# A change to a kernel

A Trainium2 kernel in raw Bass. Each change is traced through the code before it is run; then its result is given, and at the end why.

## The inputs

From the reference program:

~~~python
kernel_name = 'mk_sandwich_d1_jaxref_r4_8b419f'
~~~

The reference program's inputs, by name, type and shape:

~~~text
L0_attn_x: float32 [1, 4096, 256]
L0_attn_norm_g: float32 [256]
L0_attn_norm_b: float32 [256]
L0_attn_in_proj_w: float32 [1024, 256]
L0_attn_conv_w: float32 [512, 4]
L0_attn_conv_b: float32 [512]
L0_attn_x_proj_w: float32 [48, 512]
L0_attn_dt_proj_w: float32 [512, 16]
L0_attn_dt_proj_b: float32 [512]
L0_attn_log_A: float32 [512, 16]
L0_attn_Dp: float32 [512]
L0_attn_out_proj_w: float32 [256, 512]
L0_ffn_Wq: float32 [256, 256]
L0_ffn_bq: float32 [256]
L0_ffn_Wk: float32 [256, 256]
L0_ffn_bk: float32 [256]
L0_ffn_Wv: float32 [256, 256]
L0_ffn_bv: float32 [256]
L0_ffn_Wo: float32 [256, 256]
L0_ffn_bo: float32 [256]
L0_ffn_gW: float32 [256, 8]
L0_ffn_gb: float32 [8]
L0_ffn_W1: float32 [8, 256, 512]
L0_ffn_b1: float32 [8, 512]
L0_ffn_W2: float32 [8, 512, 256]
L0_ffn_b2: float32 [8, 256]
L0_ffn_ln1_g: float32 [256]
L0_ffn_ln1_b: float32 [256]
L0_ffn_ln2_g: float32 [256]
L0_ffn_ln2_b: float32 [256]
~~~

## The kernel

This version passes the check below. Parts that the changes do not touch are left out, as marked.

~~~python
from contextlib import ExitStack
import numpy as np
import concourse.bass as bass
from concourse import mybir
F32 = mybir.dt.float32
BF16 = mybir.dt.bfloat16
ALU = mybir.AluOpType
ACT = mybir.ActivationFunctionType
X = mybir.AxisListType.X
P = 128
T = 4096
D = 256
KT = D // P
CH = 512
NCH = T // CH
TT = CH // P
# ... lines 17 to 19 left out
R = 16
# ... lines 21 to 23 left out
HD = D // H
NE = 8
# ... lines 26 to 32 left out
NB = H * NCH
NT = T // P
UNITS = NT // 2
class Scratch:
    def __init__(self, nc):
        self.x1 = nc.dram_tensor("x1_scratch", (T, D), F32).ap()
        self.src = nc.dram_tensor("src_scratch", (T, D), F32).ap()
# ... lines 40 to 42 left out
        self.attn = nc.dram_tensor("attn_scratch", (T, D), F32).ap()
def settled(engine, sem, value):
    engine.wait_ge(sem, value)
def inverse_deviations(nc, pool, sems, n, mv, powers, met):
    _, var_ready, rstd_ready, rstd, eps_added = sems
    settled(pool, *met)
    pool.wait_ge(var_ready, n)
    nc.gpsimd.tensor_tensor(rstd[:, :], mv[:, :, 1], powers[:, 0, :], ALU.add).then_inc(eps_added, 1)
    settled(pool, *met)
    pool.wait_ge(eps_added, n)
    nc.gpsimd.tensor_tensor(rstd[:, :], rstd[:, :], powers[:, 1, :], ALU.pow).then_inc(rstd_ready, 1)
def layernorm(nc, dve, src, dst, stats, mv, sems, n, done, value):
    stats_done, var_ready, rstd_ready, rstd, _ = sems
    for t in range(TT):
        last = nc.vector.bn_stats(stats[:, t, :], src(t))
    last.then_inc(stats_done, 1)
    dve.wait_ge(stats_done, n)
    nc.vector.memset(rstd[:, 0:1], 0.0)
    for t in range(TT):
        last = nc.vector.bn_aggr(mv[:, t, :], stats[:, t, :])
    last.then_inc(var_ready, 1)
    dve.wait_ge(rstd_ready, n)
    for t in range(TT):
        last = nc.vector.tensor_scalar(dst(t), src(t), mv[:, t, 0:1], rstd[:, t:t + 1], ALU.subtract, ALU.mult)
    last.then_inc(done, 1)
    dve.wait_ge(done, value)
def token_rows(dram, chunk):
    rows = dram[chunk * CH:(chunk + 1) * CH, :] if type(chunk) is int else dram[bass.ds(chunk * CH, CH), :]
    return rows.rearrange("(t p) d -> p t d", p=P)
def mamba_stage(nc, a, scr):
    ctx, stage = ExitStack(), "mamba"
    with ctx:
        def sb(name, shape, dt=F32):
            return ctx.enter_context(nc.sbuf_tensor(f"{stage}_{name}", shape, dt))
        def sem(name):
            return ctx.enter_context(nc.semaphore(f"{stage}_{name}"))
        ident = sb("ident", [P, P])
        w_in = sb("w_in", [P, KT, 2 * DI])
# ... lines 81 to 83 left out
        w_qkv = sb("w_qkv", [P, KT, 3, D])
# ... lines 85 to 87 left out
        d_skip = sb("d_skip", [P, CT])
        a_neg = sb("a_neg", [P, CT, NS])
        norm_g = sb("norm_g", [P, KT])
        norm_b = sb("norm_b", [P, KT])
        qk_b = sb("qk_b", [P, 4])
        bv_rows = sb("bv_rows", [P, D])
        conv_diag = sb("conv_diag", [P, CT, TAPS, P])
# ... lines 95 to 102 stand in the diff
        xc = sb("xc", [P, CT, CH])
        xp = sb("xp", [XP, CH])
        xp_parts = sb("xp_parts", [P, SPLITS, CH], BF16)
        soft = sb("soft", [P, CT, CH])
        delta = sb("delta", [P, CT, CH])
        dx = sb("dx", [P, CT, CH])
        dA = sb("dA", [P, 2, CT, CH])
# ... lines 110 to 114 left out
        x1c = sb("x1c", [P, TT, D])
        srcc = sb("srcc", [P, TT, D])
        vc = sb("vc", [P, TT, D])
# ... lines 118 to 121 left out
        stats = sb("stats", [P, TT, 6])
        mv = sb("mv", [P, TT, 2])
        rstd = sb("rstd", [P, TT])
        powers = sb("powers", [P, 2, TT])
        table_warm = sb("table_warm", [P, 1])
        bank = ctx.enter_context(nc.psum_tensor("m_bank", [P, 8, CH], F32))
        (weights_in, x_in, consts_zero, consts_set, signs, diags, xm_ready, xmT_ps, xmT_ready, inproj_ps, halo_done,
         xs_ready, zs_ready, conv_ps, xc_ready, xp_ps, xp_ready, parts_ready, dt_ps, abs_done, exp_done,
         soft_ready, delta_ready, dx_ready, bc_ps, dA_ready, c_ready, dBx_ready, scan_done, carry_done,
         hc_ready, y_added, yg_ready, mo_ps, src_ready, srcT_ps, srcT_ready, qk_ps, qk_biased, qk_hi,
         qk_rest, qk_mid, qk_parts_ready, v_ps, v_ready, stored, xn0_ready, mo_ready,
         mo_normal, x1_ready, stats_done, var_ready, rstd_ready, eps_added) = [sem(n) for n in (
             "weights_in x_in consts_zero consts_set signs diags xm_ready xmT_ps xmT_ready inproj_ps halo_done "
             "xs_ready zs_ready conv_ps xc_ready xp_ps xp_ready parts_ready dt_ps abs_done exp_done "
             "soft_ready delta_ready dx_ready bc_ps dA_ready c_ready dBx_ready scan_done carry_done "
             "hc_ready y_added yg_ready mo_ps src_ready srcT_ps srcT_ready qk_ps qk_biased qk_hi "
             "qk_rest qk_mid qk_parts_ready v_ps v_ready stored xn0_ready mo_ready "
             "mo_normal x1_ready stats_done var_ready rstd_ready eps_added").split()]
        STORES = 3 + 2 * SPLITS * 2
        ln_sems = stats_done, var_ready, rstd_ready, rstd, eps_added
        block = ctx.enter_context(nc.Block())
        loads = [
# ... lines 144 to 159 left out
            (bv_rows[:, :], a["bv"].rearrange("(o d) -> o d", o=1).broadcast_to((P, D))),
        ]
        met = weights_in, 16 * len(loads)
        @block.sync
        def _(sp):
            sp.dma_start(xin[:, 0, :, :], token_rows(a["x"], 0)).then_inc(x_in, 16)
            for dst, src in loads:
                sp.dma_start(dst, src).then_inc(weights_in, 16)
            sp.wait_ge(x_in, 16)
            sp.dma_start(xin[:, 1, :, :], token_rows(a["x"], 1)).then_inc(x_in, 16)
            with sp.Fori(0, NCH) as c:
                settled(sp, *met)
                sp.wait_ge(src_ready, c + 1)
                settled(sp, *met)
                sp.wait_ge(x_in, 16 * (c + 2))
                sp.dma_start(xin[:, bass.ds(c % 2, 1), :, :].rearrange("p o t d -> p (o t) d"),
                             token_rows(a["x"], (c + 2) % NCH)).then_inc(x_in, 16)
# ... lines 177 to 183 stand in the diff
                for n in range(SPLITS):
                    for i, dram in ((0, scr.q), (1, scr.k)):
                        for j in range(2):
                            sp.dma_start(dram[n, j * P:(j + 1) * P, bass.ds(c * CH, CH)],
                                         qk_parts[:, n, 2 * i + j, :]).then_inc(stored, 16)
            sp.wait_ge(x_in, 16 * (NCH + 2))
            sp.wait_ge(stored, 16 * (STORES * NCH + 1))
        @block.gpsimd
        def _(pool):
# ... lines 193 to 201 left out
            nc.gpsimd.memset(powers[:, 0, :], EPS).then_inc(consts_set, 1)
            nc.gpsimd.memset(powers[:, 1, :], -0.5).then_inc(consts_set, 1)
            pool.wait_ge(consts_set, 5)
            pool.sem_inc(hc_ready, 2)
            pool.sem_inc(y_added, 2)
            pool.sem_inc(scan_done, 2 * CT)
# ... lines 208 to 217 stand in the diff
                        pool.wait_ge(c_ready, u + 2)
                        pool.wait_ge(scan_done, (u + 3) * CT)
                        pool.wait_ge(y_added, u + 1)
                        nc.gpsimd.tensor_tensor(hc[:, half, :, :], hs[:, half, :, :],
# ... lines 222 to 228 stand in the diff
            nc.vector.memset(xs[:, :, :], 0.0).then_inc(diags, 1)
            dve.wait_ge(weights_in, 16 * len(loads))
            for ct in range(CT):
                for k in range(TAPS):
                    nc.vector.tensor_scalar(conv_diag[:, ct, k, :], ident[:, :], conv_w[:, ct, k:k + 1], None,
                                            ALU.mult).then_inc(diags, 1)
                nc.vector.tensor_scalar(skip_diag[:, ct, :], ident[:, :], d_skip[:, ct:ct + 1], None,
                                        ALU.mult).then_inc(diags, 1)
# ... lines 237 to 252 stand in the diff
                nc.vector.tensor_copy(xp_parts[0:XP, 0, :], xp[:, :]).then_inc(xp_ready, 1)
                dve.wait_ge(xp_ready, 4 * c + 2)
                nc.vector.tensor_tensor(qk[0:XP, 0, :], xp[:, :], xp_parts[0:XP, 0, :], ALU.subtract).then_inc(xp_ready, 1)
                dve.wait_ge(xp_ready, 4 * c + 3)
                nc.vector.tensor_copy(xp_parts[0:XP, 1, :], qk[0:XP, 0, :]).then_inc(xp_ready, 1)
                dve.wait_ge(xp_ready, 4 * c + 4)
                nc.vector.tensor_tensor(xp_parts[0:XP, 2, :], qk[0:XP, 0, :], xp_parts[0:XP, 1, :],
                                        ALU.subtract).then_inc(parts_ready, 1)
                dve.wait_ge(soft_ready, c + 1)
                nc.vector.tensor_tensor(delta[:, :, :], delta[:, :, :], soft[:, :, :], ALU.add).then_inc(delta_ready, 1)
                dve.wait_ge(delta_ready, c + 1)
                nc.vector.tensor_tensor(dx[:, :, :], delta[:, :, :], xc[:, :, :], ALU.mult).then_inc(dx_ready, 1)
                settled(dve, *met)
                dve.wait_ge(dx_ready, c + 1)
                with dve.Fori(0, NS // 2) as s2:
                    for half in range(2):
                        u = c * NS + s2 * 2 + half
                        own_carry = bass.ds(s2 * 2 + half, 1)
                        dve.wait_ge(bc_ps, u + 1)
                        nc.vector.tensor_tensor(dBx[:, :, :], dx[:, :, :], bank[:, 4 + half:5 + half, :].broadcast_to((P, CT, CH)),
                                                ALU.mult).then_inc(dBx_ready, 1)
# ... lines 274 to 276 left out
                        for ct in range(CT):
                            nc.vector.tensor_tensor_scan(hs[:, half, ct, :], dA[:, half, ct, :], dBx[:, ct, :],
                                                         carry[:, own_carry, ct], ALU.mult, ALU.add).then_inc(scan_done, 1)
                        dve.wait_ge(scan_done, (u + 3) * CT)
                        nc.vector.tensor_scalar(carry[:, own_carry, :].rearrange("p o c -> p (o c)"),
                                                hs[:, half, :, CH - 1], 1.0, None, ALU.mult).then_inc(carry_done, 1)
                dve.wait_ge(carry_done, NS * (c + 1))
# ... lines 284 to 301 stand in the diff
                                        ALU.subtract).then_inc(qk_parts_ready, 1)
                dve.wait_ge(qk_parts_ready, c + 1)
        @block.scalar
        def _(act):
            act.wait_ge(weights_in, 16 * len(loads))
            nc.scalar.activation(a_neg[:, :, :], a_neg[:, :, :], ACT.Exp).then_inc(signs, 1)
            act.wait_ge(diags, CT * (TAPS + 1) + 2)
            with act.Fori(0, NCH) as c:
                act.wait_ge(xmT_ps, c + 1)
                for k in range(KT):
# ... lines 312 to 331 left out
                with act.Fori(0, NS // 2) as s2:
                    for half in range(2):
                        u = c * NS + s2 * 2 + half
                        act.wait_ge(scan_done, (u + 1) * CT)
                        for ct in range(CT):
                            nc.scalar.activation(dA[:, half, ct, :], delta[:, ct, :], ACT.Exp,
                                                 scale=a_neg[:, ct, bass.ds(s2 * 2 + half, 1)]).then_inc(dA_ready, 1)
                        act.wait_ge(bc_ps, u + 1)
                        act.wait_ge(hc_ready, u + 1)
                        nc.scalar.activation(c_rows[:, half, :], bank[:, 6 + half, :], ACT.Copy).then_inc(c_ready, 1)
                act.wait_ge(srcT_ps, c + 1)
                nc.scalar.activation(srcT[:, :, :], bank[:, 0:KT, :], ACT.Copy).then_inc(srcT_ready, 1)
# ... lines 344 to 352 left out
        def _(pe):
            pe.wait_ge(diags, CT * (TAPS + 1) + 2)
            with pe.Fori(0, NCH) as c:
                def transposed(src, done):
                    for k in range(KT):
                        for t in range(TT):
                            last = nc.tensor.transpose(bank[:, k, t * P:(t + 1) * P], src[:, t, k * P:(k + 1) * P],
                                                       ident[:, :])
                    last.then_inc(done, 1)
                pe.wait_ge(xm_ready, c + 1)
# ... lines 363 to 368 stand in the diff
                                                start=k == 0, stop=k == KT - 1)
                    last.then_inc(inproj_ps, 1)
                for j in range(CT):
                    pe.wait_ge(xs_ready, CT * c + j + 1)
                    for k in range(TAPS):
                        last = nc.tensor.matmul(bank[:, 2 + j, :], conv_diag[:, j, k, :], xs[:, j, k:k + CH],
                                                start=k == 0, stop=k == TAPS - 1)
# ... lines 376 to 386 left out
                def state_rows(s, half):
                    for i in range(2):
                        for n in range(SPLITS):
                            last = nc.tensor.matmul(
                                bank[:, 4 + 2 * i + half, :],
                                select[:, bass.ds(i * NS + s, 1), :].rearrange("r o p -> r (o p)"), xp_parts[:, n, :],
                                start=n == 0, stop=n == SPLITS - 1)
                    last.then_inc(bc_ps, 1)
                def add_state(u, half):
                    pe.wait_ge(hc_ready, u + 3)
                    for ct in range(CT):
                        last = nc.tensor.matmul(bank[:, ct, :], ident[:, :], hc[:, half, ct, :],
                                                start=False, stop=True, skip_group_check=True)
                    last.then_inc(y_added, 1)
                for half in range(2):
                    state_rows(half, half)
# ... lines 403 to 406 left out
                with pe.Fori(0, NS // 2 - 1) as s2:
                    for half in range(2):
                        u = c * NS + s2 * 2 + half
                        pe.wait_ge(dBx_ready, u + 2)
                        pe.wait_ge(c_ready, u + 2)
                        state_rows(s2 * 2 + half + 2, half)
                        add_state(u, half)
                for half in range(2):
                    add_state(c * NS + NS - 2 + half, half)
# ... lines 416 to 422 left out
                pe.wait_ge(src_ready, c + 1)
                transposed(srcc, srcT_ps)
                pe.wait_ge(srcT_ready, c + 1)
                for i, b in enumerate((2, 3, 6, 7)):
                    for k in range(KT):
                        last = nc.tensor.matmul(bank[:, b, :], w_qkv[:, k, i // 2, (i % 2) * P:(i % 2 + 1) * P],
                                                srcT[:, k, :], start=k == 0, stop=k == KT - 1)
                    last.then_inc(qk_ps, 1)
                for t in range(TT):
                    for k in range(KT):
                        last = nc.tensor.matmul(bank[:, 4 + t // 2, (t % 2) * D:(t % 2 + 1) * D],
                                                srcT[:, k, t * P:(t + 1) * P], w_qkv[:, k, 2, :],
                                                start=k == 0, stop=k == KT - 1)
                last.then_inc(v_ps, 1)
MAX_JOBS = TT * NCH
EARLY = 12
PAIRS = UNITS // 2
NP = 4
def attention_stage(nc, a, scr):
    ctx, stage = ExitStack(), "attention"
    with ctx:
        def sb(name, shape, dt=F32):
            return ctx.enter_context(nc.sbuf_tensor(f"{stage}_{name}", shape, dt))
        def sem(name):
            return ctx.enter_context(nc.semaphore(f"{stage}_{name}"))
# ... lines 448 to 453 left out
        attn = sb("attn", [P, NT, D])
# ... lines 455 to 462 left out
        bank = ctx.enter_context(nc.psum_tensor(f"{stage}_bank", [P, 8, CH], F32))
        SCORES, MAXES, OUT, SMALL = 0, 4, 6, 7
        (zeroed, consts, q_in, v_in, heads_in, vh_ready, scored, exp_done, pv_done, max_scored, max_done, negated,
         parts_done, max_rows, rows_ready, oT_ready, summed, inverted, normal, early_moved, stored) = [sem(n) for n in (
             "zeroed consts q_in v_in heads_in vh_ready scored exp_done pv_done max_scored max_done negated "
             "parts_done max_rows rows_ready oT_ready summed inverted normal early_moved stored").split()]
        HEAD_LOADS = 2 * TERMS
        block = ctx.enter_context(nc.Block())
        def ring(b):
            return (b % (2 * NCH)) * CH
        def load_head(sp, h, half):
            rows = bass.ds(h * HD, HD)
            cols = slice(half * T, (half + 1) * T) if type(half) is int else bass.ds(half * T, T)
            for i, n in enumerate((0, 0, 0, 1, 1, 2)):
                sp.dma_start(qst[i * HD:(i + 1) * HD, cols], scr.q[n, rows, :]).then_inc(heads_in, 16)
            for i, n in ((0, 3), (3, 2), (5, 1)):
                for j in range(n):
                    sp.dma_start(kst[(i + j) * HD:(i + j + 1) * HD, cols], scr.k[j, rows, :]).then_inc(heads_in, 16)
        @block.sync
        def _(sp):
            sp.wait_ge(consts, 1)
            load_head(sp, 0, 0)
            sp.dma_start(vtok[:, :, :], scr.v.rearrange("(t p) d -> p t d", p=P)).then_inc(v_in, 16)
            sp.wait_ge(heads_in, 16 * HEAD_LOADS)
            load_head(sp, 1, 1)
            with sp.Fori(2, H) as h:
                sp.wait_ge(heads_in, 16 * HEAD_LOADS * h)
                settled(sp, consts, 1)
                sp.wait_ge(pv_done, NCH * (h - 1) * PAIRS)
# ... lines 492 to 494 left out
            sp.dma_start(scr.attn.rearrange("(t p) d -> p t d", p=P), attn[:, :, :]).then_inc(stored, 16)
            sp.wait_ge(stored, 16)
        @block.gpsimd
        def _(pool):
# ... lines 499 to 512 left out
            pool.sem_inc(summed, 1)
            nc.gpsimd.tensor_copy(vh[:, :, 0:HD], vtok[:, :, 0:HD]).then_inc(vh_ready, 1)
            with pool.Fori(1, H) as h:
                pool.wait_ge(pv_done, NCH * h * PAIRS)
                settled(pool, v_in, 16)
                nc.gpsimd.tensor_copy(vh[:, :, 0:HD], vtok[:, :, bass.ds(h * HD, HD)]).then_inc(vh_ready, 1)
        CONSTS = 3 + P // VW
        @block.scalar
        def _(act):
# ... lines 522 to 537 left out
            with act.Fori(1, NB) as b:
# ... lines 539 to 541 left out
        def _(dve):
            dve.wait_ge(consts, CONSTS)
            small = bank[:, SMALL, 0:TT * VW].rearrange("p (t w) -> p t w", w=VW)
            def scale_by_sums(b):
                dve.wait_ge(inverted, b + 1)
                tiles = slice(b % NCH * TT, b % NCH * TT + TT) if type(b) is int else bass.ds(b % NCH * TT, TT)
                head = slice(b // NCH * HD, b // NCH * HD + HD) if type(b) is int else bass.ds(b // NCH * HD, HD)
                nc.vector.tensor_tensor(attn[:, tiles, head], small[:, :, 0:HD],
                                        sums[:, :].rearrange("p (t o) -> p t o", o=1).broadcast_to((P, TT, HD)),
                                        ALU.mult).then_inc(normal, 1)
# ... lines 552 to 555 left out
            def take_maxima(b, n0, n1):
                for n in range(n0, n1):
                    dve.wait_ge(max_scored, b * MAX_JOBS + n + 1)
                    dst = mx_early if n < EARLY else mx
                    nc.vector.reduce_max(dst[:, n:n + 1], bank[:, MAXES + n % 2, :], X).then_inc(max_done, 1)
            def maxima(b, normal_of, early):
# ... lines 562 to 576 left out
                nc.vector.tensor_reduce(neg_max[:, :], mx[:, :].rearrange("p (t c) -> p t c", c=NCH), X, ALU.max, negate=True).then_inc(negated, 1)
# ... lines 578 to 595 left out
                cols = slice(ring(b), ring(b) + CH) if type(b) is int else bass.ds(ring(b), CH)
# ... lines 597 to 602 left out
            with dve.Fori(2, NB - 1) as b:
# ... lines 604 to 608 left out
        def _(pe):
            pe.wait_ge(consts, CONSTS)
            def columns(start, n):
                return slice(start, start + n) if type(start) is int else bass.ds(start, n)
            def score_product(b, u, i):
                if i == 0 and u >= 2:
                    pe.wait_ge(exp_done, b * UNITS + u - 1)
                last = nc.tensor.matmul(bank[:, SCORES + 2 * (u % 2) + i, :],
                                        kst[0:KR + SPLITS, columns(b // NCH % 2 * T + (2 * u + i) * P, P)],
# ... lines 618 to 620 left out
            def max_job(b, n, first=False):
                if not (first and n < 2):
                    pe.wait_ge(max_done, b * MAX_JOBS + n - 1)
                nc.tensor.matmul(bank[:, MAXES + n % 2, :],
                                 qst[0:KR, columns(ring(b) + n // NCH * P, P)],
                                 kst[0:KR, columns(b // NCH % 2 * T + n % NCH * CH, CH)],
# ... lines 627 to 646 left out
            def one_block(b, first, left):
# ... lines 648 to 651 left out
                if left > 1:
                    pe.wait_ge(heads_in, ((b + 2) // NCH + 1) * 16 * HEAD_LOADS)
# ... lines 654 to 657 left out
                for v in range(PAIRS):
# ... lines 659 to 664 left out
                    if v == 0:
                        pe.wait_ge(vh_ready, b // NCH + 1)
# ... lines 667 to 682 left out
            for n in range(8, EARLY):
                max_job(1, n)
            one_block(0, True, 2)
            with pe.Fori(1, NB - 2) as b:
                one_block(b, False, 2)
            one_block(NB - 2, False, 1)
# ... lines 689 to 694 stand in the diff
        def sb(name, shape, dt=F32):
            return ctx.enter_context(nc.sbuf_tensor(f"{stage}_{name}", shape, dt))
        def sem(name):
            return ctx.enter_context(nc.semaphore(f"{stage}_{name}"))
        w1 = sb("w1", [P, KT, NE, FF])
        w2 = sb("w2", [P, NE, FT, D])
        wo = sb("wo", [P, KT, D])
        gw = sb("gw", [P, KT, NE])
        b1 = sb("b1", [P, NE * FT])
        b2 = sb("b2", [NE, D])
        rows = {n: sb(n + "_rows", [P, D]) for n in ("bo", "ln1_g", "ln1_b", "ln2_g", "ln2_b")}
        gb_rows = sb("gb_rows", [P, NE])
        ident = sb("ident", [P, P])
        before = sb("before", [P, NE, NE])
        powers = sb("powers", [P, 2, TT])
        table_warm = sb("table_warm", [P, 1])
        at_in = sb("at_in", [P, TT, D])
        src_in = sb("src_in", [P, TT, D])
        x1_in = sb("x1_in", [P, TT, D])
        atT = sb("atT", [P, KT, CH])
        xa = sb("xa", [P, TT, D])
        xn = sb("xn", [P, TT, D])
        xaT = sb("xaT", [P, KT, CH])
        hT = sb("hT", [P, 2, FT, CH])
        acc = sb("acc", [P, TT, D])
        outc = sb("outc", [P, TT, D])
        logits = sb("logits", [P, TT, NE])
        gates = sb("gates", [P, TT, NE])
        top = sb("top", [P, TT])
        over = sb("over", [P, TT, NE, NE])
        ties = sb("ties", [P, TT, NE, NE])
        rank = sb("rank", [P, TT, NE])
        weights = sb("weights", [P, TT, NE])
        wT = sb("wT", [NE, CH])
        stats = sb("stats", [P, TT, 6])
        mv = sb("mv", [P, TT, 2])
        rstd = sb("rstd", [P, TT])
# ... lines 732 to 743 stand in the diff
            return a[name].rearrange("(o d) -> o d", o=1).broadcast_to((P, width))
        loads = [
            (wo[:, :, :], a["Wo"].rearrange("(k p) n -> p k n", p=P)),
            (gw[:, :, :], a["gW"].rearrange("(k p) n -> p k n", p=P)),
            (b1[:, :], a["b1"]),
            (b2[:, :], a["b2"]),
            (gb_rows[:, :], to_rows("gb", NE)),
            *[(r[:, :], to_rows(n, D)) for n, r in rows.items()],
            *[(w1[:, k, :, :], a["W1"][:, k * P:(k + 1) * P, :].rearrange("e p f -> p e f")) for k in range(KT)],
            *[(w2[:, e, :, :], a["W2"][e, :, :].rearrange("(f p) d -> p f d", p=P)) for e in range(NE)],
        ]
        met = weights_in, 16 * len(loads)
        @block.sync
        def _(sp):
            sp.dma_start(at_in[:, :, :], token_rows(scr.attn, 0)).then_inc(at_loaded, 16)
            sp.dma_start(src_in[:, :, :], token_rows(scr.src, 0)).then_inc(src_loaded, 16)
            sp.dma_start(x1_in[:, :, :], token_rows(scr.x1, 0)).then_inc(x1_loaded, 16)
# ... lines 761 to 779 stand in the diff
        def _(pool):
            nc.gpsimd.memset(ident[:, :], 0.0).then_inc(zeroed, 1)
            nc.gpsimd.memset(before[:, :, :], 1.0).then_inc(zeroed, 1)
            nc.gpsimd.memset(powers[:, 0, :], EPS).then_inc(zeroed, 1)
            nc.gpsimd.memset(powers[:, 1, :], -0.5).then_inc(zeroed, 1)
            pool.wait_ge(zeroed, 4)
            nc.gpsimd.affine_select(out=ident[:, :], in_=ident[:, :], compare_op=ALU.not_equal, fill=1.0,
                                    base=0, pattern=[[-1, P]], channel_multiplier=1).then_inc(consts, 1)
            nc.gpsimd.affine_select(out=before[:, :, :], in_=before[:, :, :], compare_op=ALU.is_gt, fill=0.0,
                                    base=0, pattern=[[1, NE], [-1, NE]], channel_multiplier=0).then_inc(consts, 1)
# ... lines 790 to 806 stand in the diff
                nc.scalar.activation(gates[:, :, :], logits[:, :, :], ACT.Exp).then_inc(exp_done, 1)
                for e in range(NE):
                    if e == 1:
                        act.wait_ge(wT_ps, c + 1)
                        nc.scalar.activation(wT[:, :], bank[0:NE, 7, :], ACT.Copy).then_inc(wT_ready, 1)
                    if e >= 2:
                        act.wait_ge(y_ps, c * NE + e - 1)
                    for f in range(FT):
# ... lines 815 to 820 stand in the diff
            dve.wait_ge(*met)
            def over_tiles(v):
# ... lines 823 to 839 stand in the diff
                nc.vector.tensor_tensor(logits[:, :, :], pl, over_tiles(gb_rows), ALU.add).then_inc(gate_steps, 1)
                dve.wait_ge(gate_steps, base + 1)
                nc.vector.reduce_max(top[:, :], logits[:, :, :], X).then_inc(gate_steps, 1)
                dve.wait_ge(gate_steps, base + 2)
                def per_token(v):
                    return v[:, :].rearrange("p (t o) -> p t o", o=1).broadcast_to((P, TT, NE))
# ... lines 846 to 851 left out
                nc.vector.tensor_tensor(gates[:, :, :], gates[:, :, :], per_token(top), ALU.mult).then_inc(gate_steps, 1)
                dve.wait_ge(gate_steps, base + 5)
                others = [gates[:, :, :].rearrange("p t (o j) -> p t o j", o=1).broadcast_to((P, TT, NE, NE))[:, t, :, :]
                          for t in range(TT)]
                own = [gates[:, :, :].rearrange("p t (e o) -> p t e o", o=1).broadcast_to((P, TT, NE, NE))[:, t, :, :]
# ... lines 857 to 862 left out
                for t in range(TT):
                    last = nc.vector.tensor_tensor(ties[:, t, :, :], ties[:, t, :, :], before[:, :, :], ALU.mult)
                last.then_inc(gate_steps, 1)
                dve.wait_ge(gate_steps, base + 7)
                nc.vector.tensor_tensor(over[:, :, :, :], over[:, :, :, :], ties[:, :, :, :], ALU.add).then_inc(gate_steps, 1)
                dve.wait_ge(gate_steps, base + 8)
                nc.vector.reduce_sum(rank[:, :, :], over[:, :, :, :], X).then_inc(gate_steps, 1)
                dve.wait_ge(gate_steps, base + 9)
# ... lines 871 to 878 stand in the diff
                    for t in range(TT):
                        last = nc.vector.scalar_tensor_tensor(acc[:, t, :], y[:, t, :], weights[:, t, e:e + 1], acc[:, t, :],
# ... lines 881 to 894 stand in the diff
        @block.tensor
        def _(pe):
            pe.wait_ge(consts, 2)
            pe.wait_ge(*met)
            def transposed(src, done):
                for k in range(KT):
                    for t in range(TT):
                        last = nc.tensor.transpose(bank[:, k, t * P:(t + 1) * P], src[:, t, k * P:(k + 1) * P], ident[:, :])
                last.then_inc(done, 1)
            def by_tokens(first, lhsT, rhs, n, done):
                for t in range(TT):
                    for k in range(n):
# ... lines 907 to 920 stand in the diff
                                                start=k == 0, stop=k == KT - 1)
                last.then_inc(gates_ps, 1)
                def hidden(e):
                    for f in range(FT):
                        if e:
                            pe.wait_ge(h_ready, (c * NE + e - 1) * FT + f + 1)
                        for k in range(KT):
                            last = nc.tensor.matmul(bank[:, 2 + f, :], w1[:, k, e, f * P:(f + 1) * P], xaT[:, k, :],
                                                    start=k == 0, stop=k == KT - 1)
                        last.then_inc(h_ps, 1)
                hidden(0)
                pe.wait_ge(weights_ready, c + 1)
                for t in range(TT):
                    last = nc.tensor.transpose(bank[0:NE, 7, t * P:(t + 1) * P], weights[:, t, :], ident[:, :])
                last.then_inc(wT_ps, 1)
                hidden(1)
                pe.wait_ge(wT_ready, c + 1)
                by_tokens(0, lambda k, t: wT[:, t * P:(t + 1) * P], lambda k: b2[:, :], 1, bias_ps)
# ... lines 939 to 944 stand in the diff
def layouts(z):
    p = {k[len("L0_attn_"):]: np.asarray(v) for k, v in z.items() if k.startswith("L0_attn_")}
    f = {k[len("L0_ffn_"):]: np.asarray(v) for k, v in z.items() if k.startswith("L0_ffn_")}
    def columns(v):
        return v.reshape(-1, P).T
    return {
# ... lines 951 to 955 left out
        "b1": f["b1"].reshape(NE * FT, P).T,
        **{k: f[k] for k in ("Wq", "Wk", "Wv", "bv", "Wo", "bo", "gW", "gb", "W1", "W2", "b2",
                             "ln1_g", "ln1_b", "ln2_g", "ln2_b")},
    }
def program(nc, a, out):
    scr = Scratch(nc)
    mamba_stage(nc, a, scr)
    attention_stage(nc, a, scr)
    expert_stage(nc, a, scr, out)
# ... lines 965 to 977 left out
~~~

## The check

Each version is built for the chip and then run in the instruction-level simulator with its race detector on. The run must end, and the outputs must be finite and agree with the reference within bounds. A version can fail by a data race, a semaphore race, a deadlock, NaN or inf, wrong values, a read of memory that it has not written, or a refusal by the build. The simulator fills memory that was never written with NaN and refuses most reads of bytes that still belong to an earlier tile.

## Change 1, to the kernel above

~~~diff
--- before.py
+++ after.py
@@ -95,8 +95,9 @@
         skip_diag = sb("skip_diag", [P, CT, P])
         select = sb("select", [P, 2 * NS, P], BF16)
         xin = sb("xin", [P, 2, TT, D])
-        xn0 = sb("xn0", [P, TT, D])
+        xn0 = sb("xn0", [P, 2, TT, D])
         xm = sb("xm", [P, TT, D])
+        mo = sb("mo", [P, TT, D])
         xmT = sb("xmT", [P, KT, CH])
         xs = sb("xs", [P, CT, TAPS - 1 + CH])
         zs = sb("zs", [P, CT, CH])
@@ -177,7 +178,7 @@
                 sp.dma_start(token_rows(scr.x1, c), x1c[:, :, :]).then_inc(stored, 16)
                 sp.dma_start(token_rows(scr.src, c), srcc[:, :, :]).then_inc(stored, 16)
                 settled(sp, *met)
-                sp.wait_ge(v_ready, c + 1)
+                sp.wait_ge(v_ready, c + 2)
                 sp.dma_start(token_rows(scr.v, c), vc[:, :, :]).then_inc(stored, 16)
                 settled(sp, *met)
                 sp.wait_ge(qk_parts_ready, c + 1)
@@ -208,10 +209,13 @@
             pool.sem_inc(dBx_ready, 1)
             pool.sem_inc(c_ready, 1)
             pool.sem_inc(qk_biased, 4)
+            pool.sem_inc(v_ready, 1)
             pool.sem_inc(stored, 16)
+            for n in range(2):
+                inverse_deviations(nc, pool, ln_sems, n + 1, mv, powers, met)
             with pool.Fori(0, NCH) as c:
                 for n in range(2):
-                    inverse_deviations(nc, pool, ln_sems, 4 * c + n + 1, mv, powers, met)
+                    inverse_deviations(nc, pool, ln_sems, 4 * c + n + 3, mv, powers, met)
                 with pool.Fori(0, NS // 2) as s2:
                     for half in range(2):
                         u = c * NS + s2 * 2 + half
@@ -222,7 +226,7 @@
                                                 c_rows[:, half:half + 1, :].broadcast_to((P, CT, CH)),
                                                 ALU.mult).then_inc(hc_ready, 1)
                 for n in range(2, 4):
-                    inverse_deviations(nc, pool, ln_sems, 4 * c + n + 1, mv, powers, met)
+                    inverse_deviations(nc, pool, ln_sems, 4 * c + n + 3, mv, powers, met)
         @block.vector
         def _(dve):
             dve.wait_ge(consts_set, 5)
@@ -237,16 +241,21 @@
             dve.wait_ge(signs, 1)
             nc.vector.tensor_scalar(a_neg[:, :, :], a_neg[:, :, :], -1.0, None, ALU.mult).then_inc(diags, 1)
             dve.wait_ge(diags, CT * (TAPS + 1) + 2)
+            def normal_inputs(c, half, n):
+                src = xin[:, half, :, :].rearrange("p o t d -> p (o t) d")
+                dst = xn0[:, half, :, :].rearrange("p o t d -> p (o t) d")
+                dve.wait_ge(x_in, 16 * (c + 1))
+                nc.vector.memset(rstd[:, 0:1], 0.0)
+                layernorm(nc, dve, lambda t: src[:, t, :], lambda t: dst[:, t, :], stats, mv, ln_sems, n, xn0_ready, c + 1)
+                layernorm(nc, dve, lambda t: dst[:, t, :], lambda t: xm[:, t, :], stats, mv, ln_sems, n + 1, xm_ready, c + 1)
+            normal_inputs(0, slice(0, 1), 1)
             with dve.Fori(0, NCH) as c:
-                dve.wait_ge(x_in, 16 * (c + 1))
-                xc_in = xin[:, bass.ds(c % 2, 1), :, :].rearrange("p o t d -> p (o t) d")
-                layernorm(nc, dve, lambda t: xc_in[:, t, :], lambda t: xn0[:, t, :], stats, mv, ln_sems, 4 * c + 1, xn0_ready, c + 1)
-                layernorm(nc, dve, lambda t: xn0[:, t, :], lambda t: xm[:, t, :], stats, mv, ln_sems, 4 * c + 2, xm_ready, c + 1)
                 nc.vector.tensor_copy(xs[:, :, 0:TAPS - 1], xs[:, :, CH:CH + TAPS - 1]).then_inc(halo_done, 1)
                 dve.wait_ge(halo_done, c + 1)
                 for j in range(CT):
                     dve.wait_ge(inproj_ps, 2 * CT * c + j + 1)
                     nc.vector.tensor_copy(xs[:, j, TAPS - 1:], bank[:, 2 + j, :]).then_inc(xs_ready, 1)
+                normal_inputs(c + 1, bass.ds((c + 1) % 2, 1), 4 * c + 3)
                 dve.wait_ge(xp_ps, c + 1)
                 nc.vector.tensor_copy(xp[:, :], bank[0:XP, 6, :]).then_inc(xp_ready, 1)
                 dve.wait_ge(xp_ready, 4 * c + 1)
@@ -284,18 +293,20 @@
                 dve.wait_ge(y_added, NS * (c + 1) + 2)
                 nc.vector.tensor_tensor(yg[:, :, :], bank[:, 0:CT, :], zs[:, :, :], ALU.mult).then_inc(yg_ready, 1)
                 dve.wait_ge(mo_ps, c + 1)
-                mo = bank[:, 4:6, :].rearrange("p b (h d) -> p (b h) d", d=D)
-                nc.vector.tensor_tensor(xm[:, :, :], mo, xn0[:, :, :], ALU.add).then_inc(mo_ready, 1)
+                tokens_ps = bank[:, 4:6, :].rearrange("p b (h d) -> p (b h) d", d=D)
+                nc.vector.tensor_tensor(mo[:, :, :], tokens_ps, xn0[:, bass.ds(c % 2, 1), :, :].rearrange("p o t d -> p (o t) d"),
+                                        ALU.add).then_inc(mo_ready, 1)
                 dve.wait_ge(mo_ready, c + 1)
-                layernorm(nc, dve, lambda t: xm[:, t, :], lambda t: xm[:, t, :], stats, mv, ln_sems, 4 * c + 3, mo_normal, c + 1)
+                layernorm(nc, dve, lambda t: mo[:, t, :], lambda t: mo[:, t, :], stats, mv, ln_sems, 4 * c + 5, mo_normal, c + 1)
                 dve.wait_ge(stored, 16 * (STORES * c + 1))
-                nc.vector.tensor_tensor(x1c[:, :, :], xm[:, :, :], xc_in, ALU.add).then_inc(x1_ready, 1)
+                nc.vector.tensor_tensor(x1c[:, :, :], mo[:, :, :], xin[:, bass.ds(c % 2, 1), :, :].rearrange("p o t d -> p (o t) d"),
+                                        ALU.add).then_inc(x1_ready, 1)
                 dve.wait_ge(x1_ready, c + 1)
-                layernorm(nc, dve, lambda t: x1c[:, t, :], lambda t: srcc[:, t, :], stats, mv, ln_sems, 4 * c + 4, src_ready, c + 1)
+                layernorm(nc, dve, lambda t: x1c[:, t, :], lambda t: srcc[:, t, :], stats, mv, ln_sems, 4 * c + 6, src_ready, c + 1)
                 dve.wait_ge(qk_hi, c + 1)
                 nc.vector.tensor_tensor(qk[:, :, :], qk[:, :, :], qk_parts[:, 0, :, :], ALU.subtract).then_inc(qk_rest, 1)
                 dve.wait_ge(v_ps, c + 1)
-                nc.vector.tensor_tensor(vc[:, :, :], mo, bv_rows[:, :].rearrange("p (o d) -> p o d", o=1)
+                nc.vector.tensor_tensor(vc[:, :, :], tokens_ps, bv_rows[:, :].rearrange("p (o d) -> p o d", o=1)
                                         .broadcast_to((P, TT, D)), ALU.add).then_inc(v_ready, 1)
                 dve.wait_ge(qk_mid, c + 1)
                 nc.vector.tensor_tensor(qk_parts[:, 2, :, :], qk[:, :, :], qk_parts[:, 1, :, :],
@@ -363,6 +374,7 @@
                 pe.wait_ge(qk_biased, 4 * (c + 1))
                 transposed(xm, xmT_ps)
                 pe.wait_ge(xmT_ready, KT * (c + 1))
+                pe.wait_ge(v_ready, c + 1)
                 for j in range(2 * CT):
                     for k in range(KT):
                         last = nc.tensor.matmul(bank[:, (2 + j) % 8, :], w_in[:, k, j * P:(j + 1) * P], xmT[:, k, :],
@@ -689,6 +701,7 @@
             one_block(NB - 1, False, 0)
             pe.wait_ge(normal, NB - 1)
             add_groups(NB - 1)
+NEXT_AT = 2
 def expert_stage(nc, a, scr, out):
     ctx, stage = ExitStack(), "experts"
     with ctx:
@@ -732,12 +745,12 @@
         bank = ctx.enter_context(nc.psum_tensor(f"{stage}_bank", [P, 8, CH], F32))
         (weights_in, at_loaded, src_loaded, x1_loaded, zeroed, consts, atT_ps, atT_ready, wo_ps, added, src_used,
          normal1, xa_ready, xaT_ps, xaT_ready, gates_ps, gate_steps, shifted, exp_done, weights_ready, wT_ps, wT_ready,
-         bias_ps, h_ps, h_ready, y_ps, y_added, x2_ready, normal2, out_ready, stored, stats_done, var_ready,
-         rstd_ready, eps_added, moe_normal) = [sem(n) for n in (
+         bias_ps, h_ps, h_ready, y_ps, y_added, normal2, out_ready, stored, stats_done, var_ready,
+         rstd_ready, eps_added, moe_normal, attn_added, scaled) = [sem(n) for n in (
              "weights_in at_loaded src_loaded x1_loaded zeroed consts atT_ps atT_ready wo_ps added src_used "
              "normal1 xa_ready xaT_ps xaT_ready gates_ps gate_steps shifted exp_done weights_ready wT_ps wT_ready "
-             "bias_ps h_ps h_ready y_ps y_added x2_ready normal2 out_ready stored stats_done var_ready "
-             "rstd_ready eps_added moe_normal").split()]
+             "bias_ps h_ps h_ready y_ps y_added normal2 out_ready stored stats_done var_ready "
+             "rstd_ready eps_added moe_normal attn_added scaled").split()]
         ln_sems = stats_done, var_ready, rstd_ready, rstd, eps_added
         block = ctx.enter_context(nc.Block())
         def to_rows(name, width):
@@ -761,19 +774,23 @@
             for dst, src in loads:
                 sp.dma_start(dst, src).then_inc(weights_in, 16)
             sp.wait_ge(*met)
+            sp.wait_ge(atT_ps, 1)
+            sp.dma_start(at_in[:, :, :], token_rows(scr.attn, 1)).then_inc(at_loaded, 16)
+            sp.wait_ge(src_used, 1)
+            sp.dma_start(src_in[:, :, :], token_rows(scr.src, 1)).then_inc(src_loaded, 16)
             with sp.Fori(0, NCH) as c:
                 settled(sp, *met)
-                sp.wait_ge(atT_ps, c + 1)
-                sp.dma_start(at_in[:, :, :], token_rows(scr.attn, (c + 1) % NCH)).then_inc(at_loaded, 16)
+                sp.wait_ge(atT_ps, c + 2)
+                sp.dma_start(at_in[:, :, :], token_rows(scr.attn, (c + 2) % NCH)).then_inc(at_loaded, 16)
                 settled(sp, *met)
-                sp.wait_ge(src_used, c + 1)
-                sp.dma_start(src_in[:, :, :], token_rows(scr.src, (c + 1) % NCH)).then_inc(src_loaded, 16)
+                sp.wait_ge(src_used, c + 2)
+                sp.dma_start(src_in[:, :, :], token_rows(scr.src, (c + 2) % NCH)).then_inc(src_loaded, 16)
                 settled(sp, *met)
                 sp.wait_ge(out_ready, c + 1)
                 sp.dma_start(x1_in[:, :, :], token_rows(scr.x1, (c + 1) % NCH)).then_inc(x1_loaded, 16)
                 sp.dma_start(token_rows(out, c), outc[:, :, :]).then_inc(stored, 16)
-            sp.wait_ge(at_loaded, 16 * (NCH + 1))
-            sp.wait_ge(src_loaded, 16 * (NCH + 1))
+            sp.wait_ge(at_loaded, 16 * (NCH + 2))
+            sp.wait_ge(src_loaded, 16 * (NCH + 2))
             sp.wait_ge(x1_loaded, 16 * (NCH + 1))
             sp.wait_ge(stored, 16 * (NCH + 1))
         @block.gpsimd
@@ -790,17 +807,20 @@
             pool.wait_ge(*met)
             pool.sem_inc(y_added, 1)
             pool.sem_inc(stored, 16)
+            inverse_deviations(nc, pool, ln_sems, 1, mv, powers, met)
             with pool.Fori(0, NCH) as c:
                 for n in range(3):
-                    inverse_deviations(nc, pool, ln_sems, 3 * c + n + 1, mv, powers, met)
+                    inverse_deviations(nc, pool, ln_sems, 3 * c + n + 2, mv, powers, met)
         @block.scalar
         def _(act):
             act.wait_ge(consts, 2)
             act.wait_ge(*met)
             nc.scalar.activation(table_warm[:, :], ident[:, 0:1], ACT.Exp).then_inc(zeroed, 1)
-            with act.Fori(0, NCH) as c:
+            def attention_out(c):
                 act.wait_ge(atT_ps, c + 1)
                 nc.scalar.activation(atT[:, :, :], bank[:, 0:KT, :], ACT.Copy).then_inc(atT_ready, 1)
+            attention_out(0)
+            with act.Fori(0, NCH) as c:
                 act.wait_ge(xaT_ps, c + 1)
                 nc.scalar.activation(xaT[:, :, :], bank[:, 0:KT, :], ACT.Copy).then_inc(xaT_ready, 1)
                 act.wait_ge(shifted, c + 1)
@@ -815,6 +835,8 @@
                         act.wait_ge(h_ps, (c * NE + e) * FT + f + 1)
                         nc.scalar.activation(hT[:, e % 2, f, :], bank[:, 2 + f, :], ACT.Relu,
                                              bias=b1[:, e * FT + f:e * FT + f + 1]).then_inc(h_ready, 1)
+                    if e == NEXT_AT + 1:
+                        attention_out(c + 1)
         @block.vector
         def _(dve):
             dve.wait_ge(consts, 2)
@@ -823,17 +845,19 @@
                 return v[:, :].rearrange("p (o d) -> p o d", o=1).broadcast_to((P, TT, v.shape[-1]))
             def halves(first):
                 return bank[:, first:first + 2, :].rearrange("p b (h d) -> p (b h) d", d=D)
-            with dve.Fori(0, NCH) as c:
+            def block_input(c, n):
                 dve.wait_ge(wo_ps, c + 1)
-                nc.vector.tensor_tensor(xa[:, :, :], halves(2), over_tiles(rows["bo"]), ALU.add).then_inc(added, 1)
+                nc.vector.tensor_tensor(xa[:, :, :], halves(0), over_tiles(rows["bo"]), ALU.add).then_inc(attn_added, 1)
                 dve.wait_ge(src_loaded, 16 * (c + 1))
-                dve.wait_ge(added, 4 * c + 1)
+                dve.wait_ge(attn_added, c + 1)
                 nc.vector.tensor_tensor(xa[:, :, :], xa[:, :, :], src_in[:, :, :], ALU.add).then_inc(src_used, 1)
                 dve.wait_ge(src_used, c + 1)
-                layernorm(nc, dve, lambda t: xa[:, t, :], lambda t: xn[:, t, :], stats, mv, ln_sems, 3 * c + 1, normal1, c + 1)
-                nc.vector.tensor_tensor(xn[:, :, :], xn[:, :, :], over_tiles(rows["ln1_g"]), ALU.mult).then_inc(added, 1)
-                dve.wait_ge(added, 4 * c + 2)
+                layernorm(nc, dve, lambda t: xa[:, t, :], lambda t: xn[:, t, :], stats, mv, ln_sems, n, normal1, c + 1)
+                nc.vector.tensor_tensor(xn[:, :, :], xn[:, :, :], over_tiles(rows["ln1_g"]), ALU.mult).then_inc(scaled, 1)
+                dve.wait_ge(scaled, c + 1)
                 nc.vector.tensor_tensor(xa[:, :, :], xn[:, :, :], over_tiles(rows["ln1_b"]), ALU.add).then_inc(xa_ready, 1)
+            block_input(0, 1)
+            with dve.Fori(0, NCH) as c:
                 base = 9 * c
                 dve.wait_ge(gates_ps, c + 1)
                 pl = bank[:, 6, 0:TT * NE].rearrange("p (t e) -> p t e", e=NE)
@@ -871,8 +895,8 @@
                 nc.vector.scalar_tensor_tensor(weights[:, :, :], rank[:, :, :], 1.5, gates[:, :, :], ALU.is_lt, ALU.mult
                                                ).then_inc(weights_ready, 1)
                 dve.wait_ge(bias_ps, c + 1)
-                nc.vector.tensor_copy(acc[:, :, :], halves(0)).then_inc(added, 1)
-                dve.wait_ge(added, 4 * c + 3)
+                nc.vector.tensor_tensor(acc[:, :, :], halves(0), xa[:, :, :], ALU.add).then_inc(added, 1)
+                dve.wait_ge(added, 2 * c + 1)
                 for e in range(NE):
                     dve.wait_ge(y_ps, c * NE + e + 1)
                     y = halves(6)
@@ -881,14 +905,14 @@
                                                               ALU.mult, ALU.add)
                     last.then_inc(y_added, 1)
                     dve.wait_ge(y_added, c * NE + e + 2)
-                nc.vector.tensor_tensor(acc[:, :, :], acc[:, :, :], xa[:, :, :], ALU.add).then_inc(x2_ready, 1)
-                dve.wait_ge(x2_ready, c + 1)
-                layernorm(nc, dve, lambda t: acc[:, t, :], lambda t: xn[:, t, :], stats, mv, ln_sems, 3 * c + 2, normal2, 2 * c + 1)
+                    if e == NEXT_AT + 1:
+                        block_input(c + 1, 3 * c + 2)
+                layernorm(nc, dve, lambda t: acc[:, t, :], lambda t: xn[:, t, :], stats, mv, ln_sems, 3 * c + 3, normal2, 2 * c + 1)
                 nc.vector.tensor_tensor(xn[:, :, :], xn[:, :, :], over_tiles(rows["ln2_g"]), ALU.mult).then_inc(added, 1)
-                dve.wait_ge(added, 4 * c + 4)
+                dve.wait_ge(added, 2 * c + 2)
                 nc.vector.tensor_tensor(acc[:, :, :], xn[:, :, :], over_tiles(rows["ln2_b"]), ALU.add).then_inc(moe_normal, 1)
                 dve.wait_ge(moe_normal, c + 1)
-                layernorm(nc, dve, lambda t: acc[:, t, :], lambda t: xn[:, t, :], stats, mv, ln_sems, 3 * c + 3, normal2, 2 * c + 2)
+                layernorm(nc, dve, lambda t: acc[:, t, :], lambda t: xn[:, t, :], stats, mv, ln_sems, 3 * c + 4, normal2, 2 * c + 2)
                 dve.wait_ge(x1_loaded, 16 * (c + 1))
                 dve.wait_ge(stored, 16 * (c + 1))
                 nc.vector.tensor_tensor(outc[:, :, :], xn[:, :, :], x1_in[:, :, :], ALU.add).then_inc(out_ready, 1)
@@ -907,14 +931,15 @@
                         last = nc.tensor.matmul(bank[:, first + t // 2, (t % 2) * D:(t % 2 + 1) * D], lhsT(k, t), rhs(k),
                                                 start=k == 0, stop=k == n - 1)
                 last.then_inc(done, 1)
+            pe.wait_ge(at_loaded, 16)
+            transposed(at_in, atT_ps)
+            pe.wait_ge(atT_ready, 1)
+            by_tokens(0, lambda k, t: atT[:, k, t * P:(t + 1) * P], lambda k: wo[:, k, :], KT, wo_ps)
             with pe.Fori(0, NCH) as c:
-                pe.wait_ge(at_loaded, 16 * (c + 1))
-                transposed(at_in, atT_ps)
-                pe.wait_ge(atT_ready, c + 1)
-                by_tokens(2, lambda k, t: atT[:, k, t * P:(t + 1) * P], lambda k: wo[:, k, :], KT, wo_ps)
                 pe.wait_ge(xa_ready, c + 1)
                 transposed(xa, xaT_ps)
                 pe.wait_ge(xaT_ready, c + 1)
+                pe.wait_ge(y_added, c * NE + 1)
                 for t in range(TT):
                     for k in range(KT):
                         last = nc.tensor.matmul(bank[:, 6, t * NE:(t + 1) * NE], xaT[:, k, t * P:(t + 1) * P], gw[:, k, :],
@@ -939,6 +964,12 @@
                 for e in range(NE):
                     if 1 <= e < NE - 1:
                         hidden(e + 1)
+                    if e == NEXT_AT:
+                        pe.wait_ge(at_loaded, 16 * (c + 2))
+                        transposed(at_in, atT_ps)
+                    if e == NEXT_AT + 1:
+                        pe.wait_ge(atT_ready, c + 2)
+                        by_tokens(0, lambda k, t: atT[:, k, t * P:(t + 1) * P], lambda k: wo[:, k, :], KT, wo_ps)
                     pe.wait_ge(h_ready, (c * NE + e + 1) * FT)
                     pe.wait_ge(y_added, c * NE + e + 1)
                     by_tokens(6, lambda k, t: hT[:, e % 2, k, t * P:(t + 1) * P], lambda k: w2[:, e, k, :], FT, y_ps)
~~~

### Trace

1. Hunks in order.
- Mamba SBUF: `xn0` becomes [P, 2, TT, D], and `mo` is new.
- SP: `v_ready` target c+1 becomes c+2.
- Pool: `v_ready` seeded by 1; two `inverse_deviations` before the loop; indices move to 4c+3..4c+6.
- DVE: `normal_inputs(c + 1)` runs inside trip c, after the `xs` copies, and once before the loop. The tail uses `mo`, `tokens_ps` (banks 4, 5) and `xn0` half c%2.
- PE: new `pe.wait_ge(v_ready, c + 1)` before the input projection.
- Experts semaphores: `x2_ready` goes; `attn_added` and `scaled` come.
- Experts SP: chunk 1 of attn and src is loaded before the loop; trip c loads c+2.
- Experts pool, ACT, DVE, PE: `block_input` and `attention_out` for c+1 move to e == 3, the at_in transpose to e == 2, and the Wo product to banks 0, 1 instead of 2, 3. `acc` starts from bias plus `xa`.

2. Space. `xn0` and `mo` grow 4·256·4 = 4096 bytes each, 8 KiB per partition. Several allocations are left out, so the total cannot be formed.

3. Mamba layernorm counts. DVE uses n = 1, 2 before the loop, then 4c+3, 4c+4 in `normal_inputs` and 4c+5, 4c+6 in the tail. Pool runs 1, 2, then `4 * c + n + 3` for n = 0, 1 before the state loop and n = 2, 3 after it. Trip 0 uses 3, 4, 5, 6; trip 1 starts at 7; trip 7 ends at 34 on both. The placement agrees too: DVE's first pair precedes its scan loop.

4. Does `normal_inputs(c+1)` get its input? It waits `x_in` ≥ 16(c+2). Two loads precede SP's loop, and SP trip c−1 adds one after `src_ready` ≥ c. For c=0 that is 32, the second initial load. For c=3, SP trip 2 brings 80 = 16·5. For c=7 it needs 144, from SP trip 6, which put chunk 8%8=0 into slot 0, the slot `(c + 1) % 2` reads. SP trip c overwrites slot c%2 only after `src_ready` c+1, behind the `x1c` add, the last reader of that slot. Loads never overlap on the semaphore, because SP waits 16(c+2) before each issue.

5. Is `xm` overwritten while PE transposes it? In trip c DVE has passed `inproj_ps` ≥ 8c+j+1 (2·CT = 8). Those products follow the transposes on PE and wait on `xmT_ready`. The Trainium skill's TensorE page states that matmuls start and complete in program order, so the transposes are finished. The tail no longer writes `xm`, which is what allows it to hold the next chunk.

6. `xn0` half (c+1)%2 was last read by the `mo` add of trip c−1, and `mo_ready` is awaited there. Half c%2 was written one trip earlier. Trip 0 reads half 0, written by the call before the loop under `xn0_ready` 1. The halo copy now opens the trip: trip 0 follows the diags wait over the `xs` memset and the `xm_ready` wait; later trips follow `xp_ps`, behind PE's convolution.

7. The added `memset(rstd[:, 0:1])`: could it meet Pool? Pool's previous `pow` was awaited through `rstd_ready`, and the previous readers through `done`. Pool next writes after `var_ready`, later on DVE than this memset.

8. PE can now enter trip c+1 while DVE is in the tail of trip c. Banks 0, 1: the `srcT` copy is awaited by `srcT_ready`. Banks 2, 3, 6, 7: `qk_biased` ≥ 4(c+1), with its seed of 4. Banks 4, 5 hold v, read by DVE's `vc` add. The former cover was `xm_ready` coming after that add. The new `v_ready` wait replaces it: trip 0 needs 1, the seed; trip 1 needs 2, seed plus v of trip 0; trip 7 needs 8. Can DVE's increment stand in for the seed? It follows `v_ps`, which PE reaches only after the wait. SP's c+2 includes the seed. Only DVE's last qk subtraction remains after `v_ready`, and it touches SBUF alone.

9. ACT running ahead: `zs` of trip c+1 follows the input projection, itself after `v_ready`, so after the `yg` product. `xc` needs `xs_ready` from DVE's next trip. ACT's own left-out lines cannot be checked against more than that.

10. Expert counts. Layernorms: 1, then 3c+2 (block input), 3c+3, 3c+4; Pool has 1, then `3 * c + n + 2`. `added`: two per trip, 2c+1 and 2c+2. `attn_added`, `scaled` and `normal1` rise once per `block_input`, reaching 9. All agree.

11. Expert loads. at_in: two before the loop; PE in trip c waits 16(c+2), supplied by the prologue for c=0 and by SP trip c−1 otherwise. SP trip 7 waits `atT_ps` 9: one before the loop plus eight. `src_used` reaches 9 likewise. The final waits are 16·10, matching ten loads each. A later load is issued only after the former was consumed.

12. Banks 0, 1 in trip c: xa transposes, read by ACT (`xaT_ready`); bias, read by DVE's `acc` add; then at_in transposes at e=2. Is that read over? PE at e=1 waited `y_added` ≥ 8c+2, so DVE had processed expert 0, after the `acc` add. ACT's copy is awaited by `atT_ready` c+2 before Wo. DVE reads the Wo result before `xa_ready` c+2, which gates the next transposes. Each hand-over closes.

13. Bank 6: gates of trip c+1 could now start while DVE reads y of expert 7. `y_added` ≥ 8c+1 in trip c counts the seed and all eight earlier experts, and bank 7's wT follows it.

14. Cycle question at e=2, 3. PE issues hidden(3), transposes, y(2), then hidden(4), waiting on ACT's relus of 3. ACT needs `y_ps` 8c+2 for those, then `atT_ps`, already issued; it copies, then waits `y_ps` 8c+3 for expert 4, also issued. PE gets `atT_ready`, Wo, then y(3), needing DVE's expert 2. DVE after expert 3 finds `wo_ps` c+2 issued and src loaded by SP trip c−1. No circle remains.

15. `xa` is rewritten at e=3 after its only later reader, the `acc` add (awaited through `added`), and long after PE's transposes. `xn` from `block_input` is consumed before the tail rewrites it. hT halves: ACT's next trip waits `xaT_ps`, behind y(7) on PE. The sum bias + xa + Σw·y equals the former one, up to rounding. Each new add has one PSUM input at most.

16. Forecast: no fault appears in the printed lines. The riskiest access is the input projection writing banks 4, 5 while DVE may still read v; `pe.wait_ge(v_ready, c + 1)` with the seed closes it. The residual doubt is SBUF space in mamba, with 8 KiB added and some allocations left out. A pass is expected.

Verdict before the run: it passes the check (chance of passing: 87 in 100).

### Result

The version passed the check.

## Why change 1 passed

A near version failed with a data race:

~~~text
PsumBankConflict: PSUM bank conflict (core 0): PE WRITE(m_bank) and the earlier DVE READ(m_bank) both use PSUM bank 4, partitions 0-31, and nothing orders them: the earlier instruction is DVE instruction #213 and engine PE is only synchronized with DVE instructions through #212.
Prior Instruction I-618 : DVE TensorTensor wait:S[mamba_v_ps]>=R[DVE_tmp_331] out=[dt.float32@mamba_vc_set:[[1024, 128], [1, 1024]]] in=[dt.float32@m_bank_set+2048:[[4096, 128], [1, 1024]], dt.float32@mamba_bv_rows_set:[[256, 128], [0, 4], [1, 256]]] op=AluOpType.add  update:S[mamba_v_ready]++1
[cut]
~~~

From that version to this one:

~~~diff
--- before.py
+++ after.py
@@ -179,5 +179,5 @@
                 sp.dma_start(token_rows(scr.src, c), srcc[:, :, :]).then_inc(stored, 16)
                 settled(sp, *met)
-                sp.wait_ge(v_ready, c + 1)
+                sp.wait_ge(v_ready, c + 2)
                 sp.dma_start(token_rows(scr.v, c), vc[:, :, :]).then_inc(stored, 16)
                 settled(sp, *met)
@@ -210,4 +210,5 @@
             pool.sem_inc(c_ready, 1)
             pool.sem_inc(qk_biased, 4)
+            pool.sem_inc(v_ready, 1)
             pool.sem_inc(stored, 16)
             for n in range(2):
@@ -245,4 +246,5 @@
                 dst = xn0[:, half, :, :].rearrange("p o t d -> p (o t) d")
                 dve.wait_ge(x_in, 16 * (c + 1))
+                nc.vector.memset(rstd[:, 0:1], 0.0)
                 layernorm(nc, dve, lambda t: src[:, t, :], lambda t: dst[:, t, :], stats, mv, ln_sems, n, xn0_ready, c + 1)
                 layernorm(nc, dve, lambda t: dst[:, t, :], lambda t: xm[:, t, :], stats, mv, ln_sems, n + 1, xm_ready, c + 1)
@@ -373,4 +375,5 @@
                 transposed(xm, xmT_ps)
                 pe.wait_ge(xmT_ready, KT * (c + 1))
+                pe.wait_ge(v_ready, c + 1)
                 for j in range(2 * CT):
                     for k in range(KT):
@@ -937,4 +940,5 @@
                 transposed(xa, xaT_ps)
                 pe.wait_ge(xaT_ready, c + 1)
+                pe.wait_ge(y_added, c * NE + 1)
                 for t in range(TT):
                     for k in range(KT):
~~~

The change moves the next chunk's input layernorms ahead of the tail of trip c. `xm_ready` for trip c+1 is now raised before the `vc` add of trip c, so it no longer tells PE that this add has finished reading banks 4 and 5. PE's input projection writes `bank[:, (2 + j) % 8, :]`, which is bank 4 at j = 2 and bank 5 at j = 3.

The line that keeps it right is `pe.wait_ge(v_ready, c + 1)`. With `pool.sem_inc(v_ready, 1)`, trip 0 passes on the seed, and trip c needs the add of trip c−1. The add of trip c itself cannot replace the seed, since PE raises that add's `v_ps` only after the wait. SP's target rises to c + 2 to count the seed.

The near version lacks these three edits. Its message names a PE write against DVE instruction I-618, the add that reads `m_bank_set+2048` and updates `mamba_v_ready`, on bank 4, with PE synchronized only through #212. The rule, that a PSUM bank may not be touched by two engines unordered, comes from the message and the Trainium skill's PSUM page, where the collision is per bank and quadrant. In the kernel before the change, `xm_ready` came after the add in DVE's order and covered it.

On a chip. No chip run of this version is shown, and a pass in the simulator leaves that open.

The trace in hindsight. The forecast was right. Step 8 decided it: it named banks 4 and 5, the lost cover of `xm_ready` and the seeded wait, which is the pair in the near version's message. Step 13 closes the like case on bank 6 with `y_added`, a line the near version also lacked; no run shows that conflict by itself (not run). Step 9 rested on left-out ACT lines, and step 2 left the space total open; the pass settles the space doubt for the build.

To carry over. When work for the next trip is moved ahead of a trip's tail, check which PSUM reads in that tail were ordered only by the moved semaphore, and recount every waiter on a semaphore that gains a seed.
